# A change to a kernel

A Trainium2 kernel in Tile. Each change is traced through the code before it is run; then its result is given, and at the end why.

## The inputs

From the reference program:

~~~python
kernel_name = 'mk_decoder_postln_d4_seqx_r8_d1dc69'
~~~

The reference program's inputs, by name, type and shape:

~~~text
x: float32 [8, 128, 128]
ctx_1024: float32 [8, 128, 128]
mask_Bx1xSxS2_bk1: bool [8, 1, 128, 128]
L0_attn_Wk: float32 [128, 128]
L0_attn_Wv: float32 [128, 128]
L0_attn_Wr: float32 [128, 128]
L0_attn_time_decay: float32 [128]
L0_attn_time_first: float32 [128]
L0_xattn_gamma_media: float32 [128]
L0_xattn_beta_media: float32 [128]
L0_xattn_gamma_lat: float32 [128]
L0_xattn_beta_lat: float32 [128]
L0_xattn_Wq: float32 [128, 1024]
L0_xattn_bq: float32 [1024]
L0_xattn_Wkv: float32 [128, 2048]
L0_xattn_bkv: float32 [2048]
L0_xattn_Wo: float32 [1024, 128]
L0_xattn_bo: float32 [128]
L0_ffn_router_w: float32 [8, 128]
L0_ffn_w13: float32 [8, 128, 512]
L0_ffn_w2: float32 [8, 256, 128]
L1_attn_rot_w: float32 [3, 128]
L1_attn_scale: float32 [1]
L1_attn_bias: float32 []
L1_xattn_Wq: float32 [128, 128]
L1_xattn_bq: float32 [128]
L1_xattn_Wk: float32 [128, 128]
L1_xattn_bk: float32 [128]
L1_xattn_Wv: float32 [128, 128]
L1_xattn_bv: float32 [128]
L1_xattn_Wo: float32 [128, 128]
L1_xattn_bo: float32 [128]
L1_ffn_w_gate: float32 [384, 128]
L1_ffn_w_up: float32 [384, 128]
L1_ffn_w_down: float32 [128, 384]
L2_attn_mix_k: float32 [1, 1, 128]
L2_attn_mix_v: float32 [1, 1, 128]
L2_attn_mix_r: float32 [1, 1, 128]
L2_attn_W_key: float32 [128, 128]
L2_attn_W_value: float32 [128, 128]
L2_attn_W_receptance: float32 [128, 128]
L2_attn_W_output: float32 [128, 128]
L2_attn_time_decay: float32 [16]
L2_attn_time_first: float32 [16]
L2_xattn_wq: float32 [128, 128]
L2_xattn_bq: float32 [128]
L2_xattn_wk: float32 [128, 128]
L2_xattn_bk: float32 [128]
L2_xattn_wv: float32 [128, 128]
L2_xattn_bv: float32 [128]
L2_xattn_wo: float32 [128, 128]
L2_xattn_bo: float32 [128]
L2_ffn_ln1_w: float32 [128]
L2_ffn_ln2_w: float32 [128]
L2_ffn_wq: float32 [128, 128]
L2_ffn_wk: float32 [128, 64]
L2_ffn_wv: float32 [128, 64]
L2_ffn_wo: float32 [128, 128]
L2_ffn_router_w: float32 [128, 8]
L2_ffn_w_gate: float32 [8, 128, 448]
L2_ffn_w_up: float32 [8, 128, 448]
L2_ffn_w_down: float32 [8, 448, 128]
L3_attn_A_log: float32 [64]
L3_attn_WB: float32 [64, 128]
L3_attn_WC: float32 [128, 64]
L3_attn_D: float32 [128]
L3_attn_Wg: float32 [64, 128]
L3_attn_bg: float32 [64]
L3_attn_Wout: float32 [128, 128]
L3_attn_bout: float32 [128]
L3_attn_gamma: float32 [128]
L3_attn_beta: float32 [128]
L3_ffn_router_w: float32 [160, 128]
L3_ffn_expert_bias: float32 [160]
L3_ffn_w_gate: float32 [160, 64, 128]
L3_ffn_w_down: float32 [160, 128, 64]
L3_ffn_w_gate_shared: float32 [64, 128]
L3_ffn_w_down_shared: float32 [128, 64]
~~~

## The kernel

This version passes the check below. Parts that the changes do not touch are left out, as marked.

~~~python
from contextlib import ExitStack, nullcontext
import numpy as np
import concourse.bass as bass
import concourse.tile as tile
from concourse import bass_isa, mybir
from concourse._compat import with_exitstack
F32 = mybir.dt.float32
BF16 = mybir.dt.bfloat16
U8 = mybir.dt.uint8
U32 = mybir.dt.uint32
I32 = mybir.dt.int32
AF = mybir.ActivationFunctionType
ALU = mybir.AluOpType
AX = mybir.AxisListType
PSUM = bass.MemoryType.PSUM
DRAM = bass.MemoryType.DRAM
P = 128
B = 8
T = 128
D = 128
NT = B * T
NH = 16
HD = 8
FMAX = float(np.finfo(np.float32).max)
FMIN = float(np.finfo(np.float32).tiny)
ROUND = 12582912.0
MASKED = -3.0e38
SCALE0 = float(np.float32(P ** -0.5))
RSQRT8 = float(np.float32(1.0) / np.sqrt(np.float32(8.0)))
CONST = {}
# ... lines 31 to 37 stand in the diff
    ("causal", 128),
    ("cos", 128),
    ("sin", 128),
    ("tri", 64),
    ("tidx", 128),
    ("ones", 128),
    ("below", 80),
    ("index", 1),
):
    CONST[_name] = (_at, _at + _n)
    _at += _n
# ... lines 49 to 51 left out
for _name, _n in (
# ... lines 53 to 57 left out
    ("bq0", 8),
    ("bk0", 8),
    ("bv0", 8),
    ("rot_c", 3),
    ("rot_s", 3),
    ("scale1", 1),
    ("bias1", 1),
    ("bq1", 1),
    ("bk1", 1),
    ("bq2", 1),
    ("bk2", 1),
# ... lines 69 to 76 stand in the diff
    ("beta3", 1),
    ("a_log", 1),
    ("bg", 1),
):
    VEC[_name] = (_at, _at + _n)
    _at += _n
NVEC = _at
ROW = {}
_at = 0
for _name, _n in (
    ("bo0", 128),
# ... lines 88 to 93 left out
    ("bv2", 128),
    ("bo2", 128),
# ... lines 96 to 102 left out
SQUARE = [
    "L0k", "L0r", "L0v",
    "x1q", "x1k", "x1v", "x1o",
    "a2k", "a2v", "a2r", "a2o",
# ... lines 107 to 133 left out
UP_BY = ((mybir.EngineType.Pool, 0, 6), (mybir.EngineType.DVE, 6, 8))
DOWN_BY = (
    (mybir.EngineType.SP, 0, 3), (mybir.EngineType.Activation, 3, 6),
    (mybir.EngineType.Pool, 6, 7), (mybir.EngineType.DVE, 7, 8),
# ... lines 138 to 141 left out
def tile_decoder(
# ... lines 143 to 151 left out
    rows: bass.AP,
# ... lines 153 to 162 left out
):
# ... lines 164 to 166 left out
    work = ctx.enter_context(tc.tile_pool(name="work", bufs=3))
    small = ctx.enter_context(tc.tile_pool(name="small", bufs=6))
    before_l3 = ctx.enter_context(ExitStack())
    stream = before_l3.enter_context(tc.tile_pool(name="stream", bufs=5))
    mid = before_l3.enter_context(tc.tile_pool(name="mid", bufs=1))
    third = before_l3.enter_context(tc.tile_pool(name="third", bufs=1))
    ps_tr = ctx.enter_context(tc.tile_pool(name="ps_tr", bufs=2, space=PSUM))
    ps_out = ctx.enter_context(tc.tile_pool(name="ps_out", bufs=2, space=PSUM))
    banks = ctx.enter_context(ExitStack())
    def two_pools():
        nonlocal ps_mm, ps_sc
        ps_mm = banks.enter_context(tc.tile_pool(name="ps_mm", bufs=2, space=PSUM))
        ps_sc = banks.enter_context(tc.tile_pool(name="ps_sc", bufs=2, space=PSUM))
    ps_mm = ps_sc = None
    two_pools()
    dram = ctx.enter_context(tc.tile_pool(name="dram", bufs=1, space=DRAM))
    xT0 = state.tile([P, NT], F32, tag="xT", name="xT_in")
# ... lines 184 to 213 left out
    def cst(name):
        a, b = CONST[name]
        return const_sb[:, a:b]
    def vec(name, n=P, at=0, cols=1):
        a = VEC[name][0] + at
        return vec_sb[:n, a : a + cols]
# ... lines 220 to 222 left out
    def sq(name):
        return sq_sb[:, SQUARE.index(name), :]
# ... lines 225 to 245 left out
    def tile_of(pool, tag, shape=None, bufs=None):
        return pool.tile(shape or [P, NT], F32, tag=tag, name=tag, bufs=bufs)
    turn = [0]
    def copy(dst, src):
        turn[0] += 1
        if turn[0] % 2:
            nc.vector.tensor_copy(dst, src)
        else:
            nc.scalar.copy(dst, src)
    def mm(dst, lhsT, rhs, start=True, stop=True):
        nc.tensor.matmul(dst, lhsT, rhs, start=start, stop=stop)
    def half(ap, i):
        return ap[:, i * 512 : (i + 1) * 512]
    def tok(ap, b):
        return ap[:, b * T : (b + 1) * T]
    def spread(ap, n):
        return ap.unsqueeze(2).to_broadcast([ap.shape[0], ap.shape[1], n])
    def repeat(ap, n):
        return ap.unsqueeze(1).to_broadcast([ap.shape[0], n, ap.shape[1]])
    def project(lhsT, rhs, evac, m=P):
        for i in range(2):
            ps = ps_mm.tile([P, 512], F32, tag="mm", name="ps_proj")
            mm(ps[:m], lhsT, half(rhs, i))
            evac(i, ps[:m])
    def to_T(src, evac):
        ps = ps_tr.tile([P, 4, P], F32, tag="tr", name="ps_T")
# ... lines 272 to 280 left out
    def normed(dst, src):
        mv = small.tile([P, 4, 2], F32, tag="ln_mv", name="ln_mv")
        for i in range(4):
            st = small.tile([P, 6], F32, tag="ln_st", name="ln_st")
# ... lines 285 to 302 left out
    def biased(x, name, biases=None):
        xb = work.tile([P, B, D], F32, tag="xb", name="xb", bufs=1)
        nc.gpsimd.tensor_tensor(xb, x, repeat(row(name) if biases is None else biases, B), ALU.add)
        return xb
    class Finish:
        def __init__(self, resid, last=False, turned=True, of=None):
            self.resid, self.last, self.stats = resid, last, {}
            of = of or state
            self.x = of.tile([P, B, D], F32, tag="x", name="x_nat")
            self.xT = of.tile([P, NT], F32, tag="xT", name="x_T") if turned and not last else None
        def norm(self, i, delta, scale=None):
            part = slice(4 * i, 4 * i + 4)
            h = delta
            if self.resid is not None:
                h = work.tile([P, 4, D], F32, tag="fin_h", name="fin_h", bufs=2)
                if scale is None:
                    nc.vector.tensor_tensor(h, delta, self.resid[:, part, :], ALU.add)
                elif scale.shape[1] == 1:
                    nc.vector.scalar_tensor_tensor(h, delta, scale, self.resid[:, part, :], ALU.mult, ALU.add)
                else:
                    for j in range(4):
                        nc.vector.scalar_tensor_tensor(
                            h[:, j, :], delta[:, j, :], scale[:, j : j + 1], self.resid[:, 4 * i + j, :],
                            ALU.mult, ALU.add,
                        )
            self.stats[i] = normed(self.x[:, part, :], h)
            if self.last:
                nc.sync.dma_start(out=out[:, part, :], in_=self.x[:, part, :])
        def turn(self, i):
            if not self.last:
                to_T(
                    self.x[:, 4 * i : 4 * i + 4, :],
                    lambda ps: nc.scalar.copy(half(self.xT, i), ps.rearrange("p a b -> p (a b)")),
                )
    def finish(resid, delta, last=False):
        f = Finish(resid, last)
        for i in range(2):
            f.norm(i, delta(i))
            f.turn(i)
        return f.x, f.xT
    def mm_out(lhsT, rhs, i, n=P):
        ps = ps_out.tile([P, 4, D], F32, tag="out", name="ps_o")
        for j in range(4):
            mm(ps[:, j, :], tok(lhsT, 4 * i + j)[:n], rhs)
        return ps
    def softmax8(lg):
        n = lg.shape[1]
        def few(tag, shape):
            return small.tile(shape, F32, tag=f"{tag}{n}", name=tag, bufs=2)
# ... lines 352 to 364 left out
    def top2(xt, rw, eps, bs=range(B)):
        n = len(bs)
        def few(tag, shape, bufs=2):
            return small.tile(shape, F32, tag=f"{tag}{n}", name=tag, bufs=bufs)
# ... lines 369 to 372 left out
        shape = [P, n, 8, 8]
        other = pr.unsqueeze(2).to_broadcast(shape)
        own = pr.unsqueeze(3).to_broadcast(shape)
# ... lines 376 to 403 left out
    def attention16(pool, qT, kT, values, heads, hm, mask_of, done, between=None):
# ... lines 405 to 407 left out
        ps, pT, avs, o, sh = {}, {}, {}, {}, {}
        def scores(b):
# ... lines 410 to 416 left out
            for g in range(4):
                rows = slice(32 * g, 32 * g + 32)
# ... lines 419 to 502 left out
    quantT = mid.tile([P, 9, P], F32, name="quantT")
    def quantized_weights(pool):
        blocks = quant_sb.rearrange("p a (c k) -> p (a c) k", k=32)
        am = pool.tile([P, 36], F32, name="wq_am")
        nc.vector.tensor_reduce(am, blocks, AX.X, ALU.max, apply_absolute_value=True)
# ... lines 508 to 522 left out
    class FirstAttention:
        def __init__(self, pool, x, xT):
            self.xT = xT
            self.f = Finish(x, turned=False)
            w = tile_of(pool, "l0_w", [P, 1])
            nc.scalar.activation(w, vec("decay0"), AF.Exp)
            self.nw = tile_of(pool, "l0_nw", [P, 1])
            nc.vector.tensor_scalar_mul(self.nw, w, -1.0)
            self.r, self.s = tile_of(pool, "l0_r"), tile_of(pool, "l0_s")
        def inner(self, i):
            pr = ps_mm.tile([P, 512], F32, tag="mm", name="ps_proj")
            mm(pr, sq("L0r"), half(self.xT, i))
            nc.scalar.activation(half(self.r, i), pr, AF.Sigmoid)
            pk = ps_sc.tile([P, 512], F32, tag="sc", name="ps_k")
# ... lines 537 to 542 left out
        def outer(self, i):
            self.f.norm(i, mm_out(self.s, sq("L0v"), i))
# ... lines 545 to 555 left out
                ps = ps_mm.tile([P, 4, P], F32, tag="mm", name="ps_w")
# ... lines 557 to 565 left out
            ps = ps_sc.tile([P, 3, 8], F32, tag="sc", name="ps_b")
# ... lines 567 to 572 left out
            ps = ps_mm.tile([P, D], F32, tag="mm", name="ps_r")
# ... lines 574 to 587 left out
    class Rows:
        def __init__(self, src, i, stats=None):
            self.src, self.i, self.given = src, i, stats
            self.n = work.tile([P, 4, D], F32, tag="x0_n", name="x0_n", bufs=2)
            self.mv = small.tile([P, 4, 2], F32, tag="ln_mv", name="ln_mv")
        def stats(self, j):
            st = small.tile([P, 6], F32, tag="ln_st", name="ln_st")
# ... lines 595 to 618 left out
    class ContextAttention:
        def __init__(self, pool, x):
            self.pool = pool
            self.qs, self.pTs, self.oTs, self.sc, self.outs = {}, {}, {}, {}, {}
            self.xb = work.tile([P, B, D], F32, tag="xb", name="xb", bufs=1)
            self.x = x
            self.f = Finish(self.xb)
            self.cq = tile_of(pool, "x0_c", [P, B, 8], bufs=1)
        def biased(self, i):
            part = slice(4 * i, 4 * i + 4)
            nc.gpsimd.tensor_tensor(self.xb[:, part, :], self.x[:, part, :], repeat(row0, 4), ALU.add)
# ... lines 630 to 634 left out
        def queries(self, b):
            q = tile_of(self.pool, "x0_q", [P, 8, T])
            for g in range(2):
                ps = ps_mm.tile([P, 4, T], F32, tag="mm", name="ps_q")
                for j in range(4):
                    mm(ps[:, j, :], qk0[:, 4 * g + j, :], kvT[:, b, 1, :])
                four = slice(4 * g, 4 * g + 4)
                nc.vector.tensor_tensor(q[:, four, :], ps, spread(bias0[:, 0, four], T), ALU.add)
            self.qs[b] = q
        def scores(self, u):
            b, hp = divmod(u, 4)
            ps = ps_sc.tile([P, 2, 256], F32, tag="sc", name="ps_s")
# ... lines 647 to 682 left out
            po = ps_mm.tile([P, 4, T], F32, tag="mm", name="ps_oT")
# ... lines 684 to 714 left out
    class FirstExperts:
        def __init__(self, pool, x, xT):
            self.pool, self.xT, self.hT = pool, xT, {}
            self.f = Finish(x, of=third)
            self.acc = tile_of(pool, "e_acc", [P, B, D], bufs=1)
            nc.gpsimd.memset(self.acc, 0.0)
            self.w, self.loaded = {}, {}
# ... lines 722 to 733 left out
                pg = ps_mm.tile([P, 512], F32, tag="mm", name="ps_g")
                mm(pg, t[:, c * P : (c + 1) * P], half(self.xT, i))
                pu = ps_sc.tile([P, 512], F32, tag="sc", name="ps_u")
# ... lines 737 to 754 left out
        def norm(self, i):
            self.f.norm(i, self.acc[:, 4 * i : 4 * i + 4, :])
# ... lines 757 to 788 left out
            pg = ps_mm.tile([P, 512], F32, tag="mm", name="ps_g")
            mm(pg, gate, half(xt, i))
            pu = ps_sc.tile([P, 512], F32, tag="sc", name="ps_u")
# ... lines 792 to 803 left out
        with tc.manual_schedule(engines={mybir.EngineType.PE}):
# ... lines 805 to 824 left out
    class RotatedAttention:
        def __init__(self, pool, x, xT):
# ... lines 827 to 852 left out
        def project(self, i):
            for n, dst, engine in ((0, self.q, nc.scalar.copy), (1, self.k, nc.vector.tensor_copy)):
                ps = ps_out.tile([P, 512], F32, tag="out", name="ps_proj")
                mm(ps, self.rot[:, n, :], half(self.xT, i))
                dst[i] = tile_of(self.pool, f"l1_{n}", [P, 512], bufs=1)
                engine(dst[i], ps)
        def values(self, i):
            self.v[i] = tile_of(self.pool, "l1_v", [P, 4, D], bufs=1)
            nc.scalar.copy(self.v[i], mm_out(self.xT, self.rot[:, 2, :], i))
# ... lines 862 to 880 left out
        def outputs(self, i):
# ... lines 882 to 891 left out
            den, rd = (small.tile([P, 4], F32, tag="l1_" + t, name="l1_" + t) for t in ("den", "rd"))
# ... lines 893 to 896 left out
    class ContextAttention16:
        def __init__(self, pool, x, xT, pre, bq, bk, bv, bo, mask_of):
            self.pool, self.x, self.xT, self.pre, self.mask_of = pool, x, xT, pre, mask_of
            self.bq, self.bk, self.bv, self.bo = bq, bk, bv, bo
            self.qT, self.kT = tile_of(pool, "xa_q", bufs=1), tile_of(pool, "xa_k", bufs=1)
            self.xb = work.tile([P, B, D], F32, tag="xb", name="xb", bufs=1)
            self.f = Finish(self.xb)
        def biased(self, i):
            part = slice(4 * i, 4 * i + 4)
            nc.gpsimd.tensor_tensor(self.xb[:, part, :], self.x[:, part, :], repeat(row(self.bo), 4), ALU.add)
        def keys(self, i):
            ps = ps_out.tile([P, 512], F32, tag="out", name="ps_proj")
            mm(ps, sq(self.pre + "k"), half(ctxT_sb, i))
            nc.scalar.activation(half(self.kT, i), ps, AF.Identity, bias=vec(self.bk))
        def queries(self, i):
            ps = ps_out.tile([P, 512], F32, tag="out", name="ps_proj")
            mm(ps, sq(self.pre + "q"), half(self.xT, i))
            nc.vector.tensor_scalar(half(self.qT, i), ps, vec(self.bq), RSQRT8, ALU.add, ALU.mult)
        def values(self, i):
            ps = mm_out(ctxT_sb, sq(self.pre + "v"), i)
            bvs = row(self.bv).rearrange("p (h d) -> p h d", d=HD)
            for j in range(4):
                nc.vector.tensor_tensor(
                    vaug[j][:, :, 0:HD], ps[:, j, :].rearrange("p (h d) -> p h d", d=HD), bvs, ALU.add
                )
        def done(self, i, oT, step):
            if step == 0:
                self.f.norm(i, mm_out(oT, sq(self.pre + "o"), i))
            else:
                self.f.turn(i)
        def run(self, between=None):
            attention16(
                self.pool, self.qT, self.kT, self.values, lambda h: h, "hm4", self.mask_of, self.done, between
            )
    def first_layers(x, xT):
        with ExitStack() as open_:
            def pool_of(name, bufs, side=None):
                return open_.enter_context(tc.tile_pool(name=name, bufs=bufs, side=side))
            with tc.manual_schedule(engines={mybir.EngineType.PE}):
                with tc.tile_pool(name="l0a", bufs=1) as pool:
# ... lines 937 to 952 left out
                extra = {
# ... lines 954 to 964 left out
                    12: (lambda: fold("row"), lambda: x0.biased(0), lambda: x0.biased(1)),
                    20: (lambda: x0.f.turn(0),),
                }
                for u in range(4 * B + 3):
# ... lines 969 to 973 left out
                    for step in extra.get(u, ()):
                        step()
# ... lines 976 to 981 left out
                for k in range(4, 2 * E0 + 1):
# ... lines 983 to 985 left out
                    if k == 5:
                        x0.f.turn(1)
                    elif k == 6:
# ... lines 989 to 991 left out
                        with tc.tile_pool(name="wq", bufs=1) as pool:
# ... lines 993 to 995 left out
                    elif k == 8:
                        moe.norm(0)
                    elif k == 9:
                        moe.f.turn(0)
                    elif k == 10:
                        a1.project(0)
                        a1.values(0)
                    elif k == 11:
                        a1.scores(0)
                        x1 = ContextAttention16(
# ... lines 1006 to 1008 left out
                    elif k == 12:
                        a1.turned(0)
                        x1.keys(0)
                    elif k == 13:
                        a1.outputs(0)
                    elif k == 15:
                        a1.f.turn(0)
                        x1.biased(0)
                moe.norm(1)
                x1.queries(0)
                def between(b, at):
                    if b > 3:
                        return
                    for step in {
                        (0, 1): (lambda: x1.keys(1),),
                        (0, 2): (lambda: moe.f.turn(1), lambda: a1.project(1)),
                        (1, 0): (lambda: a1.values(1),),
                        (1, 1): (lambda: a1.scores(1),),
                        (2, 0): (lambda: a1.turned(1),),
                        (2, 1): (lambda: a1.outputs(1),),
                        (3, 1): (lambda: a1.f.turn(1), lambda: x1.queries(1), lambda: x1.biased(1)),
                    }.get((b, at), ()):
# ... lines 1031 to 1046 stand in the diff
        with tc.tile_pool(name="l1f", bufs=1) as pool:
            def one(tag):
                return tile_of(pool, tag, [P, 1])
            def wide(tag):
                return tile_of(pool, tag, [P, 3 * NT])
            def third(t, c):
                return t[:, c * NT : (c + 1) * NT]
            def sixth(t, k):
                return half(third(t, k // 2), k % 2)
            def largest(dst, src):
                nc.vector.tensor_reduce(dst, src, AX.X, ALU.max, apply_absolute_value=True)
            def over_all(tag, am):
                m, al = one(tag + "_m"), one(tag + "_al")
                nc.vector.tensor_reduce(m, am, AX.X, ALU.max)
                nc.gpsimd.partition_all_reduce(al, m, P, bass_isa.ReduceOp.max)
                return al
            def step_of(tag, al, unit):
                s, r = one(tag + "_s"), one(tag + "_r")
                if unit is None:
                    nc.vector.tensor_scalar(s, al, 1.0 / qmax, 1e-12, ALU.mult, ALU.max)
                    nc.vector.reciprocal(r, s)
                else:
                    nc.vector.tensor_scalar(s, al, per_q[unit], 1e-12, ALU.mult, ALU.max)
                    nc.vector.reciprocal(r, s)
                    nc.vector.tensor_tensor(r, r, units[unit], ALU.mult)
                return s, r
            units, per_q = {}, {}
            def unit(name, a, b):
                units[name], per_q[name] = one(name + "_u"), one(name + "_uq")
                nc.vector.tensor_tensor(units[name], a, b, ALU.mult)
                nc.vector.tensor_scalar_mul(per_q[name], units[name], 1.0 / qmax)
            def rounded(engine, dst, src, r):
                if engine is act:
                    nc.scalar.activation(dst, src, AF.Identity, bias=round_sb, scale=r)
                else:
                    nc.vector.tensor_scalar(dst, src, r, ROUND, ALU.mult, ALU.add)
# ... lines 1083 to 1086 left out
            xq, up, gate, sig = tile_of(pool, "qx"), wide("q_up"), wide("q_gate"), wide("q_sig")
            am = {n: tile_of(pool, n + "_am", [P, k]) for n, k in (("x", 2), ("g", 6), ("u", 6), ("p", 3), ("o", 3))}
            tiny = one("q_tiny")
            def project6(w0, n, dst, k):
                c, i = k % 3, k // 3
                ps = (ps_mm, ps_sc)[k % 2].tile([P, 512], F32, tag=("mm", "sc")[k % 2], name="ps_proj")
                mm(ps, quantT[:, w0 + c, :], half(xq, i))
                nc.scalar.copy(half(third(dst, c), i), ps)
                largest(am[n][:, k : k + 1], ps)
            def sigmoid(c):
                nc.scalar.activation(third(sig, c), third(gate, c), AF.Sigmoid, scale=s_g)
            def gated(c):
                t = third(sig, c)
                nc.vector.tensor_scalar(t, t, 65536.0, 65535.0, ALU.mult, ALU.min)
                nc.vector.tensor_scalar(t, t, 0.0, ROUND, ALU.max, ALU.add)
                times(t, t, third(gate, c))
                largest(am["p"][:, c : c + 1], t)
# ... lines 1104 to 1110 stand in the diff
                units["x"], per_q["x"] = s_x, one("x_uq")
                nc.vector.tensor_scalar_mul(per_q["x"], s_x, 1.0 / qmax)
                for k in range(6):
                    project6(0, "g", gate, k)
                    if k == 0:
                        nc.scalar.activation(tiny, s_x, AF.Sigmoid)
                al_g = over_all("g", am["g"])
                project6(3, "u", up, 0)
                project6(3, "u", up, 1)
                s_g, r_g = step_of("g", al_g, "x")
                for c in range(3):
                    rounded(dve, third(gate, c), third(gate, c), r_g)
                    whole(third(gate, c))
# ... lines 1124 to 1129 left out
                al_u = over_all("u", am["u"])
                gated(1)
                s_u, r_u = step_of("u", al_u, "x")
                unit("p", s_g, small_sb)
                for c in range(3):
                    rounded(act, third(up, c), third(up, c), r_u)
                    nc.scalar.activation(third(up, c), third(up, c), AF.Identity, bias=unround_sb)
                gated(2)
                al_p = over_all("p", am["p"])
                s_p, r_p = step_of("p", al_p, "p")
                unit("o", s_p, s_u)
                for c in range(3):
                    t = third(sig, c)
                    rounded(act if c else dve, t, t, r_p)
                    times(t, t, third(up, c))
                    largest(am["o"][:, c : c + 1], t)
                al_o = over_all("o", am["o"])
                nc.scalar.activation(tiny, eps5, AF.Sqrt)
                s_o, r_o = step_of("o", al_o, "o")
                for i in range(2):
                    t = sig.rearrange("p (c t) -> p c t", c=3)[:, :, 512 * i : 512 * i + 512]
# ... lines 1151 to 1233 stand in the diff
            def rms_T(pool, src, w, tag):
                dst = tile_of(pool, tag)
                for i in range(2):
                    n = tile_of(pool, "rms_n", [P, 4, D], bufs=2)
                    rms_normed(n, src[:, 4 * i : 4 * i + 4, :])
                    to_T(
                        n,
                        lambda ps: nc.scalar.activation(
                            half(dst, i), ps.rearrange("p a b -> p (a b)"), AF.Copy, scale=vec(w)
                        ),
                    )
                return dst
            with tc.tile_pool(name="l2at", bufs=1) as pool:
                hT = rms_T(pool, x, "ln1", "l2_hT")
                def turned(a, b, tag):
# ... lines 1249 to 1251 left out
                    project(
                        sq(b),
                        hT,
                        lambda i, ps: nc.vector.tensor_tensor(
                            view(half(sw, i)), view(ps), repeat(cst("sin"), 4), ALU.mult
                        ),
                    )
                    def rest(i, ps):
                        nc.vector.tensor_tensor(view(half(dst, i)), view(ps), repeat(cst("cos"), 4), ALU.mult)
                        nc.gpsimd.tensor_tensor(half(dst, i), half(dst, i), half(sw, i), ALU.add)
                    project(sq(a), hT, rest)
                    return dst
                qT, kT = turned("f2q", "f2qs", "l2_q"), turned("f2k", "f2ks", "l2_k")
                def values(i):
                    pv = ps_out.tile([P, 4, 64], F32, tag="out", name="ps_v")
                    for j in range(4):
                        mm(pv[:, j, :], tok(hT, 4 * i + j), msc("wv2"))
                    for j in range(4):
                        copy(vaug[j][:, 0:8, 0:HD], pv[:, j, :].rearrange("p (h d) -> p h d", d=HD))
                def done(i, oT, step):
                    if step == 0:
                        part = slice(4 * i, 4 * i + 4)
                        nc.vector.tensor_tensor(x2[:, part, :], mm_out(oT, sq("f2o"), i), x[:, part, :], ALU.add)
                attention16(pool, qT, kT, values, lambda h: h // 2, "hm4s", lambda b: causal_bf, done)
            with tc.tile_pool(name="l2m", bufs=2) as pool:
                hT = rms_T(keep, x2, "ln2", "l2_h2")
                xx = tile_of(pool, "l2_xx", [P, B, D], bufs=1)
                nc.gpsimd.tensor_tensor(xx, x, x2, ALU.add)
                return finish(xx, packed8(pool, hT, msc("rw2"), 0.0, w_moe2, M2, "w2_d"))
    def l3_attn(x, xT):
        S = 64
        xb = biased(x, "bout")
        with tc.tile_pool(name="l3a", bufs=1) as pool:
            a = tile_of(pool, "l3_A", [S, 1])
            nc.scalar.activation(a, vec("a_log", S), AF.Exp)
            g, u, st = (tile_of(pool, t, [S, NT]) for t in ("l3_g", "l3_u", "l3_st"))
            project(
                msc("wg3"),
                xT,
                lambda i, ps: nc.scalar.activation(half(g, i), ps, AF.Sigmoid, bias=vec("bg", S)),
                S,
            )
            project(
                msc("wb3"),
                xT,
                lambda i, ps: nc.vector.tensor_tensor(half(u, i), half(g, i), ps, ALU.mult),
                S,
            )
            for b in range(B):
                nc.vector.tensor_tensor_scan(
                    tok(st, b), a.to_broadcast([S, T]), tok(u, b), 0.0, ALU.mult, ALU.add
                )
            dx = tile_of(pool, "l3_dx", [P, B, D])
            nc.gpsimd.tensor_tensor(dx, x, repeat(row("d3"), B), ALU.mult)
# ... lines 1306 to 1324 left out
    def l3_xattn(x, xT):
        with tc.tile_pool(name="l3x", bufs=2) as pool:
            def delta(i):
                ps = ps_mm.tile([P, 4, T], F32, tag="mm", name="ps_h")
# ... lines 1329 to 1337 left out
    def l3_ffn(x, xT):
        pe, pool_, dve = mybir.EngineType.PE, mybir.EngineType.Pool, mybir.EngineType.DVE
        act, sp = mybir.EngineType.Activation, mybir.EngineType.SP
        with tc.tile_pool(name="l3f", bufs=2) as pool:
# ... lines 1342 to 1349 left out
            used = ps_mm.tile([H3, 2, B], F32, tag="mm", name="ps_used")
            hs = []
            def logits(bs):
                ps = ps_sc.tile([P, len(bs), E3], F32, tag="sc", name="ps_lg")
# ... lines 1354 to 1383 left out
                ps = ps_mm.tile([P, 512], F32, tag="mm", name="ps_proj")
# ... lines 1385 to 1395 left out
                ranks = ps_sc.tile([P, 2, 2, B], F32, tag="sc", name="ps_rank")
# ... lines 1397 to 1434 left out
            def round_of_items(k, shared):
# ... lines 1436 to 1445 left out
                lists = ps_sc.tile([1, pairs, 2], F32, tag="sc", name="ps_list")
# ... lines 1447 to 1455 left out
                    ps = ps_sc.tile([P, pairs, 2], F32, tag="sc", name="ps_comb")
# ... lines 1457 to 1466 left out
                def fetched(o):
# ... lines 1468 to 1479 left out
                    def put(e, dst, src):
                        if e is sp:
                            nc.sync.dma_start(out=dst, in_=src)
                        elif e is act:
                            nc.scalar.copy(dst, src)
                        elif e is dve:
                            nc.vector.tensor_copy(dst, src)
                        else:
                            nc.gpsimd.tensor_copy(dst, src)
                    for e, c, v in up_by:
                        put(e, wg[:, c : c + 1, :], w3[:, bass.ds(v, 1), 0, I3 * (c % 2) : I3 * (c % 2 + 1)])
                    for e, c, v in down_by:
                        rows_ = slice(I3 * (c % 2), I3 * (c % 2 + 1))
                        put(e, wd[rows_, c // 2 : c // 2 + 1, :], w3[rows_, bass.ds(v, 1), 1, :])
                    xis[o], wgs[o], wds[o] = xi, wg, wd
                def up(o):
                    ps = ps_mm.tile([P, 8, I3], F32, tag="mm", name="ps_g")
                    mm(ps, xis.pop(o), wgs.pop(o))
                    g = work.tile([P, 8, I3], F32, tag="fin_h", name="l3_g", bufs=2)
                    nc.scalar.activation(g, ps, AF.Silu)
                    gs[o] = g
                def weighted(o):
                    g = gs[o]
                    nc.vector.tensor_tensor(g, g, spread(comb[:, 8 * o : 8 * o + 8], I3), ALU.mult)
                def turned(o):
                    h = work.tile([P, 4, T], F32, tag="x0_n", name="l3_h", bufs=2)
                    to_T(gs.pop(o).rearrange("p (a j) i -> p a (j i)", j=2), lambda t: nc.scalar.copy(h, t))
                    hTs[o] = h
                def down(o):
                    po = ps_out.tile([P, D], F32, tag="out", name="ps_acc")
# ... lines 1510 to 1514 left out
                def step(o):
                    if 0 < o < N3:
                        up(o)
                    if o < N3:
                        weighted(o)
                    if o > 1:
                        down(o - 2)
                    if o + 2 < N3:
                        fetched(o + 2)
                    if 0 < o <= N3:
                        turned(o - 1)
# ... lines 1526 to 1534 left out
                for o in range(N3 - 2):
                    step(o)
                with tc.block() if shared else nullcontext():
                    if shared:
                        tc.mark_branch_hint_location("further", "LikelyTaken", engines=[dve, act, pe])
                    for o in range(N3 - 2, N3 + 2):
                        step(o)
            with tc.manual_schedule(engines={pe, pool_, dve, act, sp}):
# ... lines 1543 to 1547 left out
            with tc.If(total > N3, preferred_fallthrough_block=True, label="further"):
                with tc.manual_schedule(engines={pe, pool_, dve, act, sp}):
                    for k in range(1, -(-B * (H3 // 4) // N3)):
                        round_of_items(k, False)
            f = Finish(None, last=True)
            for i in range(2):
                f.norm(i, acc[:, 4 * i : 4 * i + 4, :])
            return f.x, f.xT
    def load_w3():
        pool = ctx.enter_context(tc.tile_pool(name="l3w", bufs=1))
        w = pool.tile([P, H3, 2, P], F32, name="w3")
        for c in range(0, H3, CH3):
            nc.sync.dma_start(out=w[:, c : c + CH3], in_=w_moe3[:, c : c + CH3])
# ... lines 1561 to 1567 stand in the diff
            w3 = load_w3()
def _constants():
    c = np.zeros((P, NCONST), np.float32)
    def put(name, a):
        lo, hi = CONST[name]
# ... lines 1573 to 1579 stand in the diff
    own = i[:, None] % 32 // HD == np.arange(4)[None, :]
    put("hm4", own)
    put("hm4s", own * RSQRT8)
    put("causal", np.where(i[None, :] <= i[:, None], 0.0, MASKED))
    inv = np.float32(1.0) / np.float32(10000.0) ** (np.arange(0, HD, 2, dtype=np.float32) / np.float32(HD))
    ang = (np.arange(T, dtype=np.float32)[:, None] * inv[None, :]).astype(np.float32)
    own = ang.T[i % 4]
    put("cos", np.cos(own))
    put("sin", np.where((i % HD < 4)[:, None], -np.sin(own), np.sin(own)))
    e = np.arange(8)
    put("tri", (e[None, :] < e[:, None]).reshape(1, 64))
    put("tidx", np.arange(T)[None, :])
    put("ones", 1.0)
    put("below", i[:, None] < np.arange(H3)[None, :])
    put("index", i[:, None])
    return c
def _packed(z):
    f = {}
    nat = lambda a: np.ascontiguousarray(a.transpose(1, 0, 2))
    chan = lambda a: np.ascontiguousarray(a.transpose(2, 0, 1).reshape(D, NT))
# ... lines 1600 to 1602 left out
    f["mask"] = np.ascontiguousarray(m.reshape(B, T, T).transpose(1, 0, 2))
    f["consts"] = _constants()
    v = np.zeros((P, NVEC), np.float32)
    def put(name, a):
        a = np.asarray(a)
        lo, hi = VEC[name]
        v[: a.shape[0], lo:hi] = a.reshape(a.shape[0], -1)
    rot = z["L1_attn_rot_w"].reshape(3, 64, 2)
    put("decay0", z["L0_attn_time_decay"])
    for n, k in (
        ("g_media", "L0_xattn_gamma_media"), ("b_media", "L0_xattn_beta_media"),
        ("g_lat", "L0_xattn_gamma_lat"), ("b_lat", "L0_xattn_beta_lat"),
        ("bq1", "L1_xattn_bq"), ("bk1", "L1_xattn_bk"), ("bq2", "L2_xattn_bq"), ("bk2", "L2_xattn_bk"),
        ("ln1", "L2_ffn_ln1_w"), ("ln2", "L2_ffn_ln2_w"),
        ("gamma3", "L3_attn_gamma"), ("beta3", "L3_attn_beta"), ("a_log", "L3_attn_A_log"), ("bg", "L3_attn_bg"),
    ):
        put(n, z[k])
    put("bq0", z["L0_xattn_bq"].reshape(8, P).T)
    put("bk0", z["L0_xattn_bkv"][:1024].reshape(8, P).T)
    put("bv0", z["L0_xattn_bkv"][1024:].reshape(8, P).T)
    put("rot_c", np.repeat(rot[:, :, 0], 2, axis=1).T)
    put("rot_s", np.repeat(rot[:, :, 1], 2, axis=1).T)
    put("scale1", np.broadcast_to(z["L1_attn_scale"].reshape(1), (P,)))
# ... lines 1626 to 1633 stand in the diff
            z["L0_xattn_bo"],
            z["L0_xattn_gamma_media"], z["L0_xattn_beta_media"], z["L0_xattn_gamma_lat"], z["L0_xattn_beta_lat"],
            z["L1_xattn_bv"], z["L1_xattn_bo"], z["L2_xattn_bv"], z["L2_xattn_bo"],
            z["L3_attn_bout"], z["L3_attn_D"], z["L3_ffn_expert_bias"],
        ]
    )
    c = np.arange(P)
    swap = c // HD * HD + (c % HD + 4) % HD
    rep = c // (2 * HD) * HD + c % HD
    repswap = c // (2 * HD) * HD + (c % HD + 4) % HD
    f["squares"] = np.ascontiguousarray(
        np.stack(
# ... lines 1646 to 1654 left out
            axis=1,
        )
    )
    g = np.zeros((P, NMISC), np.float32)
# ... lines 1659 to 1662 left out
    ):
        lo, hi = MISC[n]
        g[: a.shape[0], lo:hi] = a
    f["misc"] = g
    f["w_q0"] = np.ascontiguousarray(z["L0_xattn_Wq"].reshape(D, 8, P).transpose(2, 1, 0))
    f["w_kv0"] = np.ascontiguousarray(z["L0_xattn_Wkv"].reshape(D, 16, P).transpose(2, 1, 0))
    f["w_o0"] = np.ascontiguousarray(z["L0_xattn_Wo"].reshape(8, P, D).transpose(1, 0, 2))
    f["w_moe0"] = np.ascontiguousarray(
        np.concatenate(
            [
                z["L0_ffn_w13"].transpose(1, 0, 2),
                z["L0_ffn_w2"].reshape(E0, 2, P, D).transpose(2, 0, 1, 3).reshape(P, E0, 2 * D),
            ],
            axis=2,
        )
    )
    f["w_quant"] = np.ascontiguousarray(
        np.concatenate(
            [
                z["L1_ffn_w_gate"].reshape(3, P, D).transpose(1, 0, 2),
                z["L1_ffn_w_up"].reshape(3, P, D).transpose(1, 0, 2),
                z["L1_ffn_w_down"].reshape(D, 3, P),
            ],
            axis=1,
        )
    )
    def chunks(gate, up, down):
        parts = [a.transpose(1, 0, 2).reshape(D, -1, P) for a in (gate, up)]
        parts.append(down.reshape(-1, P, D).transpose(1, 0, 2))
        return np.ascontiguousarray(np.stack(parts, axis=2))
    f["w_moe2"] = chunks(z["L2_ffn_w_gate"], z["L2_ffn_w_up"], z["L2_ffn_w_down"])
    wg = z["L3_ffn_w_gate"].reshape(E3 * I3, D).T.reshape(D, H3, P)
    wd = z["L3_ffn_w_down"].transpose(0, 2, 1).reshape(H3, P, D).transpose(1, 0, 2)
    f["w_moe3"] = np.ascontiguousarray(np.stack([wg, wd], axis=2))
    return f
def kernel(**inputs):
# ... lines 1699 to 1703 left out
    for name, a in packed.items():
        a = np.ascontiguousarray(a)
        arrays[f"in_{name}_dram"] = a
        args.append(nc.dram_tensor(f"in_{name}_dram", a.shape, mybir.dt.from_np(a.dtype), kind="ExternalInput").ap())
# ... lines 1708 to 1712 left out
~~~

## The check

Each version is built for the chip and then run in the instruction-level simulator with its race detector on. The run must end, and the outputs must be finite and agree with the reference within bounds. A version can fail by a data race, a semaphore race, a deadlock, NaN or inf, wrong values, a read of memory that it has not written, or a refusal by the build. The simulator fills memory that was never written with NaN and refuses most reads of bytes that still belong to an earlier tile. Tile gives a tile its slot at its first write; tiles of one tag take their slots in the order in which the code first writes them, while other ready work may be reordered; a deadlock over slots is found when the kernel is built.

## Change 1, to the kernel above

~~~diff
--- before.py
+++ after.py
@@ -31,7 +31,8 @@
 _at = 0
 for _name, _n in (
     ("ident", 128),
-    ("bones", 128),
+    ("bones", 32),
+    ("heads", 128),
     ("jsign", 128),
     ("hm4", 4),
     ("hm4s", 4),
@@ -69,8 +70,8 @@
     ("mix_k", 1),
     ("mix_v", 1),
     ("mix_r", 1),
-    ("decay2", 1),
-    ("first2", 1),
+    ("decay2", 2),
+    ("first2", 2),
     ("ln1", 1),
     ("ln2", 1),
     ("gamma3", 1),
@@ -1031,16 +1032,7 @@
                         step()
                 x1.run(between)
             return x1.f.x, x1.f.xT
-    def l2_xattn(x, xT):
-        with tc.tile_pool(name="xax2", bufs=2) as pool:
-            a = ContextAttention16(pool, x, xT, "x2", "bq2", "bk2", "bv2", "bo2", lambda b: None)
-            for i in range(2):
-                a.biased(i)
-                a.keys(i)
-                a.queries(i)
-            a.run()
-            return a.f.x, a.f.xT
-    def l1_ffn(x, xT):
+    def l1_ffn(x, xT, decay):
         qmax = 32767.0
         pe, pool_ = mybir.EngineType.PE, mybir.EngineType.Pool
         dve, act = mybir.EngineType.DVE, mybir.EngineType.Activation
@@ -1104,7 +1096,11 @@
             with tc.manual_schedule(engines={pe, pool_, dve, act}):
                 for i in range(2):
                     largest(am["x"][:, i : i + 1], half(xT, i))
-                s_x, r_x = step_of("x", over_all("x", am["x"]), None)
+                decay.exponents()
+                al_x = over_all("x", am["x"])
+                decay.powers()
+                decay.weights()
+                s_x, r_x = step_of("x", al_x, None)
                 for i in range(2):
                     rounded(dve, half(xq, i), half(xT, i), r_x)
                     whole(half(xq, i))
@@ -1151,83 +1147,138 @@
                     rounded(act if i else dve, t, t, r_o)
                     whole(t)
             f = Finish(x)
-            for i in range(2):
-                ps = ps_out.tile([P, 4, D], F32, tag="out", name="ps_o")
-                for j in range(4):
-                    for c in range(3):
-                        mm(ps[:, j, :], tok(half(third(sig, c), i), j), quantT[:, 6 + c, :], c == 0, c == 2)
-                f.norm(i, ps, s_o)
-                f.turn(i)
-            return f.x, f.xT
-    def l2_attn(x, xT):
-        with tc.tile_pool(name="l2a", bufs=1) as pool:
-            def tl(tag):
-                return tile_of(pool, tag)
-            def v3(ap):
-                return ap.rearrange("p (b t) -> p b t", t=T)
-            la, eu, ew = (tile_of(pool, t, [P, 1]) for t in ("l2_la", "l2_eu", "l2_ew"))
-            nc.scalar.activation(la, vec("decay2"), AF.Exp)
+            with tc.manual_schedule(engines={pe}):
+                for i in range(2):
+                    ps = ps_out.tile([P, 4, D], F32, tag="out", name="ps_o")
+                    for j in range(4):
+                        for c in range(3):
+                            mm(ps[:, j, :], tok(half(third(sig, c), i), j), quantT[:, 6 + c, :], c == 0, c == 2)
+                    f.norm(i, ps, s_o)
+                f.turn(0)
+            return f
+    class Decay:
+        def __init__(self, pool):
+            self.la, self.eu, self.ew = (tile_of(pool, t, [P, 2]) for t in ("l2_la", "l2_eu", "l2_ew"))
+            self.apow, self.ranext = (tile_of(pool, t, [P, 2, T]) for t in ("l2_ap", "l2_ra"))
+            self.w = tile_of(pool, "l2_w", [P, 3, 2, P])
+            self.one, self.om = tile_of(pool, "l2_one", [P, 1]), tile_of(pool, "l2_om", [P, 3])
+        def exponents(self):
+            la = self.la
+            nc.scalar.activation(la, vec("decay2", cols=2), AF.Exp)
             nc.vector.tensor_scalar_mul(la, la, -1.0)
-            nc.scalar.activation(ew, la, AF.Exp)
-            nc.scalar.activation(eu, vec("first2"), AF.Exp)
-            apow, anext, ranext = (tile_of(pool, t, [P, T]) for t in ("l2_ap", "l2_an", "l2_ra"))
-            nc.scalar.activation(apow, cst("tidx"), AF.Exp, scale=la)
-            nc.vector.scalar_tensor_tensor(apow, apow, FMIN, apow, ALU.is_ge, ALU.mult)
-            nc.vector.tensor_scalar_mul(anext, apow, ew)
-            nc.vector.scalar_tensor_tensor(anext, anext, FMIN, anext, ALU.is_ge, ALU.mult)
-            nc.vector.reciprocal(ranext, anext)
-            prev = tl("l2_prev")
-            nc.gpsimd.memset(v3(prev)[:, :, 0:1], 0.0)
-            nc.gpsimd.tensor_copy(v3(prev)[:, :, 1:T], v3(xT)[:, :, 0 : T - 1])
-            def mixed(name):
-                om = small.tile([P, 1], F32, tag="l2_om", name="l2_om")
-                nc.vector.tensor_scalar(om, vec(name), -1.0, 1.0, ALU.mult, ALU.add)
-                m = tile_of(pool, "l2_m", bufs=2)
-                nc.scalar.activation(m, prev, AF.Copy, scale=om)
-                nc.vector.scalar_tensor_tensor(m, xT, vec(name), m, ALU.mult, ALU.add)
-                return m
-            ek, ekv, r = tl("l2_ek"), tl("l2_ekv"), tl("l2_r")
-            project(sq("a2k"), mixed("mix_k"), lambda i, ps: nc.scalar.activation(half(ek, i), ps, AF.Exp))
-            project(
-                sq("a2v"),
-                mixed("mix_v"),
-                lambda i, ps: nc.vector.tensor_tensor(half(ekv, i), half(ek, i), ps, ALU.mult),
-            )
-            project(sq("a2r"), mixed("mix_r"), lambda i, ps: nc.scalar.activation(half(r, i), ps, AF.Sigmoid))
-            sk = tl("l2_sk")
-            project(cst("bones"), ek, lambda i, ps: nc.scalar.copy(half(sk, i), ps))
-            def past(src, tag):
-                f, cs, st = tl("l2_f"), tl(tag + "c"), tl(tag + "s")
-                nc.vector.tensor_tensor(v3(f), v3(src), repeat(ranext, B), ALU.mult)
-                nc.gpsimd.memset(v3(cs)[:, :, 0:1], 0.0)
-                for b in range(B):
-                    nc.vector.tensor_tensor_scan(
-                        tok(cs, b)[:, 1:T],
-                        one.to_broadcast([P, T - 1]),
-                        tok(f, b)[:, 0 : T - 1],
-                        0.0,
-                        ALU.mult,
-                        ALU.add,
-                    )
-                nc.vector.tensor_tensor(v3(cs), v3(cs), repeat(apow, B), ALU.mult)
-                ok = pool.tile([P, NT], U32, tag="l2_ok", name="l2_ok")
-                nc.vector.tensor_single_scalar(ok, cs, FMAX, ALU.is_le)
+            nc.scalar.activation(self.ew, la, AF.Exp)
+            nc.scalar.activation(self.eu, vec("first2", cols=2), AF.Exp)
+            for k in range(2):
+                nc.scalar.activation(self.apow[:, k, :], cst("tidx"), AF.Exp, scale=la[:, k : k + 1])
+        def powers(self):
+            ap, an = self.apow, self.ranext
+            nc.vector.memset(self.one, 1.0)
+            nc.vector.scalar_tensor_tensor(ap, ap, FMIN, ap, ALU.is_ge, ALU.mult)
+            for k in range(2):
+                nc.vector.tensor_scalar_mul(an[:, k, :], ap[:, k, :], self.ew[:, k : k + 1])
+            nc.vector.scalar_tensor_tensor(an, an, FMIN, an, ALU.is_ge, ALU.mult)
+            nc.vector.reciprocal(an, an)
+        def weights(self):
+            for n, (w, mix) in enumerate((("a2k", "mix_k"), ("a2v", "mix_v"), ("a2r", "mix_r"))):
+                om = self.om[:, n : n + 1]
+                nc.gpsimd.tensor_scalar(om, vec(mix), -1.0, 1.0, ALU.mult, ALU.add)
+                nc.gpsimd.tensor_scalar_mul(self.w[:, n, 0, :], sq(w), vec(mix))
+                nc.gpsimd.tensor_scalar_mul(self.w[:, n, 1, :], sq(w), om)
+    class DecayAttention:
+        def __init__(self, pool, decay, x, xT):
+            self.pool, self.dec, self.xT = pool, decay, xT
+            self.f = Finish(x)
+            self.ek, self.ekv, self.r, self.rd = {}, {}, {}, {}
+        def tl(self, tag, n=4, dtype=F32, bufs=1):
+            return self.pool.tile([P, n, T], dtype, tag=f"{tag}{n}", name=tag, bufs=bufs)
+        def mixed(self, n, i):
+            ps = (ps_mm, ps_sc)[n % 2].tile([P, 4, T], F32, tag=("mm", "sc")[n % 2], name="ps_mix")
+            x = half(self.xT, i).rearrange("p (b t) -> p b t", t=T)
+            mm(ps, self.dec.w[:, n, 0, :], x, True, False)
+            mm(ps[:, :, 1:T], self.dec.w[:, n, 1, :], x[:, :, 0 : T - 1], False, True)
+            return ps
+        def keys(self, i):
+            self.ek[i] = self.tl("l2_ek", bufs=2)
+            nc.scalar.activation(self.ek[i], self.mixed(0, i), AF.Exp)
+        def values(self, i):
+            self.ekv[i] = self.tl("l2_ekv", bufs=2)
+            nc.vector.tensor_tensor(self.ekv[i], self.ek[i], self.mixed(1, i), ALU.mult)
+        def gates(self, i):
+            self.r[i] = self.tl("l2_r", bufs=2)
+            nc.scalar.activation(self.r[i], self.mixed(2, i), AF.Sigmoid)
+        def past(self, src, k):
+            n = src.shape[1]
+            f, cs, st = self.tl("l2_f", n), self.tl("l2_c", n), self.tl("l2_s", n, bufs=2)
+            ok = self.tl("l2_ok", n, U32)
+            nc.gpsimd.memset(cs[:, :, 0:1], 0.0)
+            nc.gpsimd.memset(st, 0.0)
+            nc.vector.tensor_tensor(f, src, repeat(self.dec.ranext[:, k, :], n), ALU.mult)
+            for b in range(n):
+                nc.vector.tensor_tensor_scan(
+                    cs[:, b, 1:T], self.dec.one.to_broadcast([P, T - 1]), f[:, b, 0 : T - 1],
+                    0.0, ALU.mult, ALU.add,
+                )
+            nc.vector.tensor_tensor(cs, cs, repeat(self.dec.apow[:, k, :], n), ALU.mult)
+            nc.vector.tensor_single_scalar(ok, cs, FMAX, ALU.is_le)
+            if k == 0:
                 nc.vector.tensor_scalar_max(cs, cs, -FMAX)
-                nc.gpsimd.memset(st, 0.0)
-                nc.vector.copy_predicated(st, ok, cs)
-                return st
-            one = tile_of(pool, "l2_one", [P, 1])
-            nc.vector.memset(one, 1.0)
-            den = past(sk, "l2_b")
-            nc.vector.scalar_tensor_tensor(den, sk, eu, den, ALU.mult, ALU.add)
+            nc.vector.copy_predicated(st, ok, cs)
+            nc.vector.scalar_tensor_tensor(st, src, self.dec.eu[:, k : k + 1], st, ALU.mult, ALU.add)
+            return st
+        def denominators(self, i):
+            sk = ps_out.tile([P, 1, T], F32, tag="out", name="ps_sk")
+            for b in range(4):
+                mm(sk[32 * b : 32 * b + 32, 0, :], cst("bones"), self.ek[i][:, b, :])
+            den = self.past(sk, 1)
             nc.vector.tensor_scalar_max(den, den, 1e-6)
-            rden = tl("l2_rd")
-            nc.vector.reciprocal(rden, den)
-            num = past(ekv, "l2_a")
-            nc.vector.scalar_tensor_tensor(num, ekv, eu, num, ALU.mult, ALU.add)
-            nc.gpsimd.tensor_tensor(rden, rden, r, ALU.mult)
-            nc.vector.tensor_tensor(num, num, rden, ALU.mult)
-            return finish(x, lambda i: mm_out(num, sq("a2o"), i))
+            self.rd[i] = self.tl("l2_rd", 1, bufs=2)
+            nc.vector.reciprocal(self.rd[i], den)
+        def numerators(self, i):
+            self.ekv[i] = self.past(self.ekv[i], 0)
+        def quotients(self, i):
+            ps = ps_out.tile([P, 4, T], F32, tag="out", name="ps_rd")
+            for b in range(4):
+                rows = slice(32 * b, 32 * b + 32)
+                mm(ps[:, b, :], cst("heads")[rows], self.rd[i][rows, 0, :])
+            nc.vector.tensor_tensor(self.r[i], self.r[i], ps, ALU.mult)
+            nc.vector.tensor_tensor(self.ekv[i], self.ekv[i], self.r[i], ALU.mult)
+        def outer(self, i):
+            ps = ps_out.tile([P, 4, D], F32, tag="out", name="ps_o")
+            for j in range(4):
+                mm(ps[:, j, :], self.ekv[i][:, j, :], sq("a2o"))
+            self.f.norm(i, ps)
+    def second_attentions(f1, decay):
+        with tc.tile_pool(name="xax2", bufs=2) as xpool, tc.tile_pool(name="l2a", bufs=1) as pool:
+            with tc.manual_schedule(engines={mybir.EngineType.PE}):
+                a = DecayAttention(pool, decay, f1.x, f1.xT)
+                a.keys(0)
+                a.values(0)
+                a.denominators(0)
+                x2 = ContextAttention16(xpool, a.f.x, a.f.xT, "x2", "bq2", "bk2", "bv2", "bo2", lambda b: None)
+                x2.keys(0)
+                x2.keys(1)
+                f1.turn(1)
+                a.keys(1)
+                a.values(1)
+                a.gates(0)
+                a.gates(1)
+                a.numerators(0)
+                a.quotients(0)
+                a.outer(0)
+                a.denominators(1)
+                a.f.turn(0)
+                x2.biased(0)
+                x2.queries(0)
+                def between(b, at):
+                    for step in {
+                        (0, 1): (lambda: a.numerators(1), lambda: a.quotients(1)),
+                        (0, 2): (lambda: a.outer(1),),
+                        (2, 2): (lambda: a.f.turn(1),),
+                        (3, 1): (lambda: x2.queries(1), lambda: x2.biased(1)),
+                    }.get((b, at), ()):
+                        step()
+                x2.run(between)
+            return x2.f.x, x2.f.xT
     def l2_ffn(x, xT):
         with tc.tile_pool(name="l2x", bufs=1) as keep:
             x2 = tile_of(keep, "l2_x2", [P, B, D])
@@ -1561,7 +1612,10 @@
         return w
     w3 = None
     x, xT = first_layers(x0, xT0)
-    for layer in (l1_ffn, l2_attn, l2_xattn, l2_ffn, l3_attn, l3_xattn, l3_ffn):
+    with tc.tile_pool(name="l2p", bufs=1) as pool:
+        decay = Decay(pool)
+        x, xT = second_attentions(l1_ffn(x, xT, decay), decay)
+    for layer in (l2_ffn, l3_attn, l3_xattn, l3_ffn):
         x, xT = layer(x, xT)
         if layer is l2_ffn:
             before_l3.close()
@@ -1573,7 +1627,8 @@
         c[:, lo:hi] = a
     i = np.arange(P)
     put("ident", np.eye(P))
-    put("bones", i[:, None] // HD == i[None, :] // HD)
+    put("bones", i[:, None] // HD == np.arange(32)[None, :])
+    put("heads", i[:, None] % 32 == i[None, :] // HD)
     j = np.zeros((P, P))
     j[i, i ^ 1] = np.where(i % 2 == 0, 1.0, -1.0)
     put("jsign", j)
@@ -1626,8 +1681,10 @@
     put("bias1", np.broadcast_to(z["L1_attn_bias"].reshape(1), (P,)))
     for n in ("mix_k", "mix_v", "mix_r"):
         put(n, z["L2_attn_" + n].reshape(P))
-    put("decay2", np.repeat(z["L2_attn_time_decay"], HD))
-    put("first2", np.repeat(z["L2_attn_time_first"], HD))
+    for n, k in (("decay2", "L2_attn_time_decay"), ("first2", "L2_attn_time_first")):
+        own = np.full((4, 32), -20.0, np.float32)
+        own[:, :NH] = z[k]
+        put(n, np.stack([np.repeat(z[k], HD), own.reshape(P)], axis=1))
     f["vecs"] = v
     f["rows"] = np.concatenate(
         [
~~~

### Trace

1. Hunks in order.
- `CONST`: `bones` shrinks to 32 columns, `heads` (128) is added.
- `VEC`: `decay2`, `first2` get 2 columns each.
- `l2_xattn` is removed; `l1_ffn` takes `decay`.
- `decay.exponents/powers/weights` run inside `l1_ffn`'s manual schedule, writing pool `l2p`.
- `l1_ffn` returns `f` after `turn(0)` only. `Decay`, `DecayAttention`, `second_attentions` replace `l2_attn`. PSUM tags `mm`, `sc`, `out` (2 slots each), pools `xax2`, `l2a`, state tags `x`, `xT`.
- The driver opens `l2p` around both calls.
- `bones`, `heads` constants; second column of `decay2`/`first2`, padded with -20.

2. `Decay` operands. `la` [128,2] = -exp(decay); `apow[:, k, :]` takes `scale=la[:, k:k+1]`, a [P,1] pointer. `one` is set in `powers()`, before any scan. `weights()` runs on GpSimd with SBUF operands only: `w[:, n, 0] = sq(w)*mix`, `w[:, n, 1] = sq(w)*(1-mix)`. The partition of `sq(w)` is the input channel, as is that of `mix`, so the fold equals the old `mixed`. Padding lanes: la = -exp(-20) ≈ -2e-9, apow ≈ 1, ranext ≈ 1, eu ≈ 2e-9, all finite.

3. `mixed`: does the partial second matmul accumulate correctly? `mm(ps, w[:, n, 0], x, True, False)` writes all 512 columns of one bank and sets their bits. `mm(ps[:, :, 1:T], ..., x[:, :, 0:T-1], False, True)` writes 4×127 columns, at fp32 offsets 1, 129, 257, 385. The Trainium skill, "PSUM — Partial Sum Buffer", states that a matmul without `first_mm` adds where the bit is set, so these add. Column 0 of each batch keeps only the first term, which replaces `memset(prev[:, :, 0:1], 0.0)`. The 4-byte offset is element-aligned.

4. `denominators`. Trip b=0 writes partitions 0–31, b=1 32–63, b=3 96–127, each 128 columns; lhsT `bones` is [128,32], so M=32. Row h<16 sums head h's 8 channels; rows 16–31 have zero weights and receive 0.0, so all 128 partitions are written. These are column tiles in distinct quadrants, each its own group. Partition p=32b+h matches `own.reshape(P)`. On padding rows f=0, cs=0, st=0, den=max(0,1e-6), rd=1e6, finite. `past(sk, 1)` reads PSUM twice on VectorE, each time as the only PSUM tensor input. Dropping the `-FMAX` clamp for k=1 is harmless: sk ≥ 0, and `ok` masks +inf and NaN as before.

5. `past` tags. n=1 and n=4 give separate tags (`l2_s1`, `l2_s4`). `cs` column 0 and all of `st` are memset before the reads. `l2_s4` has 2 slots for `numerators(0)` and `numerators(1)`; `l2_ek4`, `l2_ekv4`, `l2_r4`, `l2_rd1` have 2 slots for 2 tiles. Single-slot `f`, `cs`, `ok` are last read within the same call. No cycle arises here.

6. `quotients` values. `heads[32b+r, c] = (r == c//8)`, and c//8 ≤ 15, so padding rows weigh 0 × 1e6 = 0. Output `ps[c, b, t]` = rd of head c//8, batch b. The arithmetic is right.

7. `quotients` banks: do the four writes collide? `ps = ps_out.tile([P, 4, T], F32)` is 4×128×4 = 2048 bytes per partition, one bank. The loop issues `mm(ps[:, b, :], cst("heads")[rows], self.rd[i][rows, 0, :])`:
- b=0: operands at partitions 0–31, row tile 0, output bytes 0–511, partitions 0–127.
- b=1: partitions 32–63, row tile 32, bytes 512–1023, partitions 0–127.
- b=3: partitions 96–127, row tile 96, bytes 1536–2047, partitions 0–127.
K=32 in each, M=128, so every write covers all four quadrants of the same bank. The Trainium skill, "TensorE: Matmul & The Clock Gate", states that K=32 slices at partitions 32i land in distinct row groups and run concurrently. The PSUM page states that different row tiles may not write one bank at once, that software must order them, and that this raises a collision at 4 or more fp32 columns; here there are 128. All four depend on the same `rd[i]` and the same free slot, so they become ready together. Between them stand no other instruction and no data dependence: the columns are disjoint, and Tile gives two TensorE instructions queue order only. Queue order is not exclusion for concurrent row tiles. The row tiles in `attention16` (`rows = slice(32 * g, ...)`) have their destination lines left out. Nothing printed closes this: a PSUM bank conflict at `a.quotients(0)`.

8. PSUM slots under the manual TensorE order. Tag `out`: ps_o(0), ps_o(1), sk(0), x2 keys(0), keys(1), ps_rd(0), ps_o, sk(1), queries(0). keys(1) needs one of sk(0), keys(0) released; keys(0) is freed by its ScalarE activation, sk(0) by VectorE work that needs no later TensorE instruction. Each later tile's readers depend only on earlier TensorE work. Tags `mm`/`sc` are each read by the next instruction written. These slots clear.

9. Moved reads. `a.keys(1)` reads `half(f1.xT, 1)`; `f1.turn(1)` precedes it. `x2.queries(0)` follows `a.f.turn(0)`; `x2.biased(0)` follows `a.outer(0)`. `queries(1)` and `biased(1)` at (3,1) follow `turn(1)` at (2,2) and `outer(1)` at (0,2). Batch 4's scores come after (3,1) by the key order; the body of `attention16` is left out.

10. State slots. `a.f.x` is first written in `outer(0)` while `f1.x` is live until `outer(1)`: two slots, as any residual needs. `x2.f.x` is first written in `done(0)`, after `outer(1)` has freed `f1.x`. `a.f.xT` is first written after `gates(1)`, the last reader of `f1.xT`. The `bufs` of `state` is left out; two slots suffice on this order. `xb` (1 slot) has one live tile.

11. Space. `l2p` holds 1024+1024+3072 bytes plus small tiles, about 5 KiB, beside `l1f`. `l2a` now holds 2 KiB tiles: 6+3+2 = 11, or 22 KiB, plus about 3.5 KiB of n=1 tiles, far below the old set of 4 KiB tiles, though `xax2` is open alongside. The total cannot be formed.

12. Weighing. Values, initial writes and slot orders close in steps 2–6 and 8–10. A refusal for space or for an operand form such as the strided matmul output is possible but not shown. The fault that follows from printed lines is step 7: four row-tile matmuls write one `ps_rd` bank with nothing ordering them, first met at `a.quotients(0)`. The race detector is expected to report it as a PSUM bank conflict; a builder check on the same rule, or an added wait, are the lesser alternatives.

Verdict before the run: it fails with a data race (chance of passing: 27 in 100).

### Result

The version failed with a data race.

~~~text
PsumBankConflict: PSUM bank conflict (core 0): PE WRITE(ps_rd_3416) and the earlier PE WRITE(ps_rd_3416) both use PSUM bank 2, partitions 0-31, and nothing orders them: the earlier instruction is PE instruction #1181 and engine PE is only synchronized with PE instructions through #1174. PSUM collision: two Tensor Engine matmuls from different row tiles (stationary operands at SBUF partitions 0 and 32, tiling mode 32x128) write the same PSUM bank quadrant (partitions 0-127 and 0-127) without ordering. The PE array runs different row tiles of one tiling mode concurrently; on trn2 this is NRT error 1004 (PSUM_COLLISION) at 4 or more fp32 columns per matmul and silently wrong sums at 1-2 columns.
Prior Instruction I-3417 :  PE Matmult wait:S[DVE_49]>=795 out=[dt.float32@ps_rd_3416_set:[[512, 128], [1, 128]]] in=[dt.float32@l2_rd_3361_set:[[128, 32], [1, 128]], dt.float32@const_sb_98_set+160:[[1209, 32], [1, 128]]] start_tensor_calc=True stop_tensor_calc=True tile_size=(32, 128) tile_position=(0, 0) 
Current Instruction I-3418 :  PE Matmult out=[dt.float32@ps_rd_3416_set+128:[[512, 128], [1, 128]]] in=[dt.float32@l2_rd_3361_set+4096:[[128, 32], [1, 128]], dt.float32@const_sb_98_set+38848:[[1209, 32], [1, 128]]] start_tensor_calc=True stop_tensor_calc=True tile_size=(32, 128) tile_position=(32, 0) 
~~~

## Trying a fix

Step 7 found this fault. I-3417 and I-3418 are its b=0 and b=1 matmuls at `tile_position` (0, 0) and (32, 0), both writing `ps_rd_3416`, bank 2. The repair must separate row tiles by bank: one `ps_rd` tile per batch, each with its own multiply.

~~~diff
--- before.py
+++ after.py
@@ -1237,9 +1237,9 @@
             self.ekv[i] = self.past(self.ekv[i], 0)
         def quotients(self, i):
-            ps = ps_out.tile([P, 4, T], F32, tag="out", name="ps_rd")
             for b in range(4):
                 rows = slice(32 * b, 32 * b + 32)
-                mm(ps[:, b, :], cst("heads")[rows], self.rd[i][rows, 0, :])
-            nc.vector.tensor_tensor(self.r[i], self.r[i], ps, ALU.mult)
+                ps = ps_out.tile([P, T], F32, tag="out", name="ps_rd")
+                mm(ps, cst("heads")[rows], self.rd[i][rows, 0, :])
+                nc.vector.tensor_tensor(self.r[i][:, b, :], self.r[i][:, b, :], ps, ALU.mult)
             nc.vector.tensor_tensor(self.ekv[i], self.ekv[i], self.r[i], ALU.mult)
         def outer(self, i):
~~~

Live PSUM tiles never share a bank, and batches 2 and 3 reuse an `out` slot only after a VectorE multiply has read it. That multiply needs no later TensorE work, so even one free slot suffices. No SBUF is added. The remaining risk is a later fault that the first one hid, likely in the interleaving through `attention16`, whose body is mostly left out, or in the values. Chance of passing: 80 in 100.

The patched version passed the check.

The passing run confirms that separate `ps_rd` tiles satisfy the race detector and keep the outputs within bounds; the patched version was not run on a chip. It cures the fault: live tiles lie in different banks, and a reused slot waits for its reader. It gives up the single four-batch multiply. "must separate row tiles by bank" is too strong: ordering the writes, or one K=128 matmul over a zero-masked operand, would also do.

## Why change 1 failed

The deciding rule is in the Trainium skill, "PSUM — Partial Sum Buffer": different row tiles may not write one bank at the same time, and software must order them. Before the change, `l2_attn` summed and spread the heads with `project(cst("bones"), ek, ...)`, a full K=128 matmul per half, so `rden` was already per channel and no row tiles arose there.

A run on a chip would be expected to fail too: that page reports error 1004 at 4 or more fp32 columns per matmul, and these have 128 (not run on a chip).

The trace in hindsight. Step 7 decided it, with the right cause.

Steps 9 and 10 rested on left-out lines: the body of `attention16` and the `bufs` of `state`. Step 11 could not form a space total.

The failing version built and ran as far as these matmuls, which settles space, slot deadlock in the build and the form of the strided matmul output. It also shows that no builder check or added wait covered these row tiles. The patch edits `quotients` alone, so the pass supports steps 2–6, 9 and 10 in the simulator. It supports step 8 with a longer list: each call of `quotients` in the patched version takes four tiles of tag `out` in place of one. The trace named no second fault, and the pass shows none.

To carry over. When a change adds matmuls whose operands are partition slices starting at 0, 32, 64 or 96, check whether two of them from different row tiles write the same PSUM bank and quadrant with no wait that orders them. Disjoint columns and TensorE queue order do not separate different row tiles of one tiling mode.
